# A change to a kernel

A Trainium2 kernel in Tile for eight cores. Each change is traced through the code before it is run; then its result is given, and at the end why.

## The inputs

From the reference program:

~~~python
kernel_name = 'mk_adaln_d1_jaxref_r8_ce9e51'
~~~

The reference program's inputs, by name, type and shape, before any split over the cores:

~~~text
L0_attn_x: bfloat16 [8, 512, 128]
L0_attn_W_in: bfloat16 [256, 128]
L0_attn_W_state: bfloat16 [128, 128]
L0_attn_W_dt: bfloat16 [128, 128]
L0_attn_b_dt: bfloat16 [128]
L0_attn_A_log: bfloat16 [128]
L0_attn_W_C: bfloat16 [128, 128]
L0_attn_D: bfloat16 [128]
L0_attn_W_out: bfloat16 [128, 128]
L0_ffn_Wq: bfloat16 [128, 128]
L0_ffn_bq: bfloat16 [128]
L0_ffn_Wk: bfloat16 [128, 128]
L0_ffn_bk: bfloat16 [128]
L0_ffn_Wv: bfloat16 [128, 128]
L0_ffn_bv: bfloat16 [128]
L0_ffn_Wo: bfloat16 [128, 128]
L0_ffn_bo: bfloat16 [128]
L0_ffn_Wg: bfloat16 [128, 8]
L0_ffn_bg: bfloat16 [8]
L0_ffn_W1: bfloat16 [8, 128, 512]
L0_ffn_b1: bfloat16 [8, 512]
L0_ffn_W2: bfloat16 [8, 512, 128]
L0_ffn_b2: bfloat16 [8, 128]
L0_ffn_g1: bfloat16 [128]
L0_ffn_be1: bfloat16 [128]
L0_ffn_g2: bfloat16 [128]
L0_ffn_be2: bfloat16 [128]
L0_c: bfloat16 [8, 128]
L0_wmod: bfloat16 [128, 768]
~~~

## The kernel

This version passes the check below.

~~~python
import numpy as np
import ml_dtypes
from concourse import mybir
import concourse.bass as bass
BF = mybir.dt.bfloat16
F32 = mybir.dt.float32
I32 = mybir.dt.int32
AX = mybir.AxisListType
ACT = mybir.ActivationFunctionType
ALU = mybir.AluOpType
PE_, ACT_, DVE_ = mybir.EngineType.PE, mybir.EngineType.Activation, mybir.EngineType.DVE
PSUM = bass.MemoryType.PSUM
def input_shard_spec():
    all8 = ("core_a", "core_b", "hbm")
    return {"L0_attn_x": (all8, None, None), "L0_c": (all8, None)}
def _consts():
    ident = np.eye(128, dtype=np.float32)
    hm = (np.arange(128)[:, None] % 32 // 8 == np.arange(4)[None, :]).astype(np.float32)
    sw = np.eye(128, dtype=np.float32)[np.arange(128) ^ 4]
    h16 = (np.arange(128)[:, None] // 8 == np.arange(16)[None, :]).astype(np.float32)
    last = (np.arange(128) == 127).astype(np.float32)[:, None]
    c1 = np.eye(128, dtype=np.float32)
    c1[127, :] = -1.0
    c1[:, 127] = 0.0
    c = np.arange(512)
    tok = (c // 256) * 256 + 2 * (c % 128) + (c % 256) // 128
    i = np.arange(128) % 8
    inv = (1.0 / 10000.0 ** (np.arange(0, 8, 2, dtype=np.float32) / 8)).astype(np.float32)
    ang = tok[None, :].astype(np.float32) * inv[i % 4][:, None]
    cos = np.cos(ang)
    sin = np.sin(ang) * np.where(i < 4, -1.0, 1.0)[:, None]
    guard = np.concatenate([h16 @ h16.T, np.ones((128, 128)), h16], axis=1)
    return (
        guard.astype(ml_dtypes.bfloat16),
        np.concatenate([ident, hm, 1.0 - last, last, c1, sw], axis=1).astype(ml_dtypes.bfloat16),
        np.stack([cos, sin], axis=1).reshape(128, 1024).astype(ml_dtypes.bfloat16),
    )
def kernel(tc, ins, outs):
    nc = tc.nc
    out = outs[0]
    I = ins
    EPS = 1e-5
    SAFE = 75.0
    SPMAX = float(np.log(np.expm1(10.0)))
    c_guard, c_small, c_rope = _consts()
    d_guard = nc.inline_tensor(c_guard, name="cst_guard")
    d_small = nc.inline_tensor(c_small, name="cst_small")
    d_rope = nc.inline_tensor(c_rope, name="cst_rope")
    with (
        tc.sbuf_pool(name="w", bufs=1) as wp,
        tc.sbuf_pool(name="pp", bufs=14) as pp,
        tc.sbuf_pool(name="hp", bufs=3) as hp,
        tc.psum_pool(name="big", bufs=3) as big,
        tc.psum_pool(name="av", bufs=1) as avp,
        tc.psum_pool(name="ms", bufs=1) as ms,
    ):
        def W(shape, dt, name):
            return wp.tile(shape, dt, name=name)
        def chain(shape, dt, name, h):
            return (avp, ms)[h].tile(shape, dt, name=name, tag=("av", "m")[h])
        x_sb = W([128, 2, 2, 128], BF, "x_sb")
        xv = I["L0_attn_x"][0].rearrange("(h p t) d -> p h t d", h=2, p=128)
        cs = W([128, 390], BF, "cs")
        win = W([128, 2, 128], BF, "win")
        wraw = W([128, 3, 128], BF, "wraw")
        wout = W([128, 128], BF, "wout")
        wmod = W([128, 768], BF, "wmod")
        rows = [W([3, 128], BF, "rowsA"), W([4, 128], BF, "rowsB"), W([4, 128], BF, "rowsC")]
        ccol = W([128, 1], BF, "ccol")
        nc.sync.dma_start(x_sb[:, 0], xv[:, 0])
        nc.scalar.dma_start(ccol[:], I["L0_c"][:, :].rearrange("o d -> d o"))
        nc.scalar.dma_start(cs[:], d_small[:, :])
        nc.scalar.preload_act_table_set("natural_log_exp_and_others")
        nc.sync.dma_start(wmod[:], I["L0_wmod"][:, :])
        nc.sync.dma_start(wraw[:, 1], I["L0_attn_W_dt"][:, :])
        nc.sync.dma_start(win[:, 0], I["L0_attn_W_in"][0:128, :])
        nc.sync.dma_start(wraw[:, 0], I["L0_attn_W_state"][:, :])
        nc.sync.dma_start(win[:, 1], I["L0_attn_W_in"][128:256, :])
        nc.sync.dma_start(x_sb[:, 1], xv[:, 1])
        RN = [
            ["L0_attn_b_dt", "L0_attn_A_log", "L0_attn_D"],
            ["L0_ffn_bq", "L0_ffn_bk", "L0_ffn_bv", "L0_ffn_bo"],
            ["L0_ffn_g1", "L0_ffn_be1", "L0_ffn_g2", "L0_ffn_be2"],
        ]
        for k in (0, 2, 1):
            tile_, names = rows[k], RN[k]
            for r, nme in enumerate(names):
                nc.gpsimd.dma_start(tile_[r : r + 1, :], I[nme][:].unsqueeze(0))
        nc.sync.dma_start(wraw[:, 2], I["L0_attn_W_C"][:, :])
        nc.sync.dma_start(wout[:], I["L0_attn_W_out"][:, :])
        wqk = W([128, 2, 128], BF, "wqk")
        nc.sync.dma_start(wqk[:, 1], I["L0_ffn_Wk"][:, :])
        nc.sync.dma_start(wqk[:, 0], I["L0_ffn_Wq"][:, :])
        rope = W([128, 2, 512], BF, "rope")
        nc.sync.dma_start(rope[:], d_rope[:, :].rearrange("p (a b) -> p a b", a=2))
        wv = W([128, 128], BF, "wv")
        nc.sync.dma_start(wv[:], I["L0_ffn_Wv"][:, :])
        wo = W([128, 128], BF, "wo")
        nc.sync.dma_start(wo[:], I["L0_ffn_Wo"][:, :])
        wg = W([128, 8], BF, "wg")
        nc.sync.dma_start(wg[:], I["L0_ffn_Wg"][:, :])
        b2 = W([128, 128], BF, "b2")
        b1p = W([128, 8, 512], BF, "b1p")
        bgp = W([128, 8], BF, "bgp")
        nc.gpsimd.memset(b2[:], 0.0)
        nc.gpsimd.memset(bgp[:], 0.0)
        w1 = W([128, 8, 512], BF, "w1")
        w2 = W([128, 8, 4, 128], BF, "w2")
        for q in range(2):
            nc.sync.dma_start(w1[:, 4 * q : 4 * q + 4], I["L0_ffn_W1"][4 * q : 4 * q + 4].rearrange("e d f -> d e f"))
        for q in range(2):
            nc.sync.dma_start(w2[:, 4 * q : 4 * q + 4], I["L0_ffn_W2"][4 * q : 4 * q + 4].rearrange("e (c p) d -> p e c d", p=128))
        ident = cs[:, 0:128]
        eps_t = W([128, 1], F32, "eps_t")
        nc.vector.memset(eps_t[:], EPS)
        mhalf = W([128, 2], F32, "mhalf")
        nc.vector.memset(mhalf[:], -0.5)
        nc.vector.memset(b1p[:, 0:7], 0.0)
        nc.gpsimd.memset(b1p[:, 7], 0.0)
        def ln_mv(src_aps, nm):
            n = len(src_aps)
            st = W([128, n, 6], F32, nm + "_st")
            mv = W([128, n, 2], F32, nm + "_mv")
            for t, s in enumerate(src_aps):
                nc.vector.bn_stats(st[:, t], s)
            for t in range(n):
                nc.vector.bn_aggr(mv[:, t], st[:, t])
            return mv
        def ln_rstd_act(mv, nm):
            n = mv.shape[1]
            r = W([128, n], F32, nm + "_r")
            lv = W([128, n], F32, nm + "_lv")
            nc.scalar.activation(lv[:], mv[:, :, 1], ACT.Ln, bias=eps_t[:])
            nc.scalar.activation(r[:], lv[:], ACT.Exp, scale=-0.5)
            return r
        def ln_rstd_pool(mv, nm):
            n = mv.shape[1]
            r = W([128, n], F32, nm + "_r")
            lv = W([128, n], F32, nm + "_lv")
            nc.vector.tensor_scalar(lv[:], mv[:, :, 1], EPS, None, ALU.add)
            nc.gpsimd.tensor_tensor(r[:], lv[:], mhalf[:, 0:n], ALU.pow)
            return r
        def ln_stats(src_aps, nm, pool_pow):
            mv = ln_mv(src_aps, nm)
            return mv, (ln_rstd_pool if pool_pow else ln_rstd_act)(mv, nm)
        def clampg(dst, src, n, nm):
            a = W([128, n], F32, nm + "_a")
            nc.vector.scalar_tensor_tensor(a[:], src, -1.0, src, ALU.mult, ALU.max)
            s = W([128, n], F32, nm + "_s")
            nc.vector.tensor_scalar(s[:], src, 0.0, 2.0, ALU.is_ge, ALU.mult)
            nc.vector.tensor_scalar(s[:], s[:], -1.0, None, ALU.add)
            nc.vector.scalar_tensor_tensor(dst, a[:], 0.25, s[:], ALU.max, ALU.mult)
        hT = W([128, 4, 128], BF, "hT")
        h2T = W([128, 4, 128], BF, "h2T")
        qT = W([128, 512], BF, "qT")
        kT = W([128, 512], BF, "kT")
        x2 = W([128, 4, 128], F32, "x2")
        hs = W([128, 512], BF, "hs")
        KM = [W([128, 4, 256], BF, f"KM{h}") for h in range(2)]
        vaug = W([128, 4, 16, 9], BF, "vaug")
        xn = W([128, 4, 128], BF, "xn")
        xn2 = W([128, 4, 128], BF, "xn2")
        sc = W([128, 1], BF, "sc")
        ce = W([128, 2], F32, "ce")
        mod = W([128, 6], F32, "mod")
        ca1 = W([128, 1], F32, "ca1")
        cb1 = W([128, 1], F32, "cb1")
        wT = W([128, 4, 128], BF, "wT")
        A = W([128, 2, 128], BF, "A")
        col = W([128, 11], F32, "col")
        c_bdt, c_alog, c_D, _, _, c_bv, c_bo, c_g1, c_be1, c_g2, c_be2 = [col[:, k : k + 1] for k in range(11)]
        colb = W([128, 3], BF, "colb")
        rt = W([128, 4], F32, "rt")
        nrate = W([128, 1], F32, "nrate")
        hmask = W([128, 6], F32, "hmask")
        woT = W([128, 2, 128], BF, "woT")
        ga = W([128, 1], F32, "ga")
        wos = W([128, 128], BF, "wos")
        wqr = W([128, 2, 128], BF, "wqr")
        MM = W([128, 128], BF, "MM")
        w1p = W([128, 8, 512], BF, "w1p")
        bqr = W([128, 2], F32, "bqr")
        V_ = nc.vector
        S_ = nc.scalar
        T_ = nc.tensor
        def bt(shape, dt, name):
            return big.tile(shape, dt, name=name, tag="b")
        def columns(k):
            n = (3, 4, 4)[k]
            c0 = (0, 3, 7)[k]
            colps = bt([128, n], BF, f"colps{k}")
            T_.transpose(colps[:], rows[k][:], ident[0:n, 0:n])
            V_.tensor_copy(col[:, c0 : c0 + n], colps[:])
            return colps
        def apply_ln(dst, src, mv, r, h):
            for t in range(2):
                V_.tensor_scalar(dst[:, 2 * h + t], src[t], mv[:, t, 0:1], r[:, t : t + 1], ALU.subtract, ALU.mult)
        def transpose2(src, name, h):
            tp = chain([128, 2, 128], BF, f"{name}{h}", h)
            for t in range(2):
                T_.transpose(tp[:, t], src[:, 2 * h + t], ident)
            return tp
        class Half:
            def __init__(self, h):
                self.h = h
                self.sl = slice(256 * h, 256 * h + 256)
            def w(self, nm, dt=F32):
                return W([128, 256], dt, f"{nm}{self.h}")
            def stats1(self):
                self.xs = [x_sb[:, self.h, t] for t in range(2)]
                self.mv = ln_mv(self.xs, f"ln1_{self.h}")
            def rstd1_ln(self):
                self.r = W([128, 2], F32, f"ln1_{self.h}_r")
                self.lv = W([128, 2], F32, f"ln1_{self.h}_lv")
                S_.activation(self.lv[:], self.mv[:, :, 1], ACT.Ln, bias=eps_t[:])
            def rstd1_exp(self):
                S_.activation(self.r[:], self.lv[:], ACT.Exp, scale=-0.5)
            def norm1(self):
                apply_ln(xn, self.xs, self.mv, self.r, self.h)
                self.tp = transpose2(xn, "tp", self.h)
            def modulate1(self):
                dst = hT[:, 2 * self.h : 2 * self.h + 2]
                if self.h == 0:
                    V_.tensor_scalar(dst, self.tp[:], ca1[:], mod[:, 0:1], ALU.mult, ALU.add)
                else:
                    S_.activation(dst, self.tp[:], ACT.Identity, bias=mod[:, 0:1], scale=ca1[:])
                self.pz = bt([128, 4, 256], F32, f"pz{self.h}")
            def mm(self, slot, w_):
                T_.matmul(self.pz[:, slot], lhsT=w_, rhs=hT[:, 2 * self.h : 2 * self.h + 2].rearrange("d t p -> d p t"), start=True, stop=True)
            def xd_(self):
                self.xd = self.w("xd")
                V_.tensor_scalar(self.xd[:], self.pz[:, 0], c_bdt, SPMAX, ALU.add, ALU.min)
            def gs_(self):
                self.gs = self.w("gs", BF)
                V_.tensor_scalar(self.gs[:], self.pz[:, 3], -40.0, None, ALU.max)
            def decay(self, between=None):
                xe = self.w("xe")
                S_.activation(xe[:], self.xd[:], ACT.Exp)
                S_.activation(self.xd[:], xe[:], ACT.Ln, bias=1.0)
                if between:
                    between()
                self.dc = self.w("dc")
                S_.activation(self.dc[:], self.xd[:], ACT.Exp, scale=nrate[:])
            def silu_act(self, k):
                if k == 0:
                    self.sx = [self.w("eg"), self.w("lg"), self.w("sg0", BF)]
                    S_.activation(self.sx[0][:], self.gs[:], ACT.Exp, scale=-1.0)
                elif k == 1:
                    S_.activation(self.sx[1][:], self.sx[0][:], ACT.Ln, bias=1.0)
                else:
                    S_.activation(self.sx[2][:], self.sx[1][:], ACT.Exp, scale=-1.0)
            def silu_mul(self):
                self.sg = self.w("sg", BF)
                V_.tensor_tensor(self.sg[:], self.sx[2][:], self.gs[:], ALU.mult)
            def nb_(self):
                self.nb = self.w("nb")
                V_.scalar_tensor_tensor(self.nb[:], self.dc[:], -1.0, self.pz[:, 2], ALU.add, ALU.mult)
            def scan(self):
                V_.tensor_tensor_scan(hs[:, self.sl], self.dc[:], self.nb[:], 0.0 if self.h == 0 else hs[:, 255:256], ALU.mult, ALU.subtract)
            def py_(self):
                self.py = chain([128, 256], F32, f"py{self.h}", self.h)
                T_.matmul(self.py[:], lhsT=wT[:, 3], rhs=hs[:, self.sl], start=True, stop=True)
            def out_z(self):
                self.z = self.w("z", BF)
                V_.tensor_tensor(self.z[:], self.sg[:], self.py[:], ALU.mult)
            def out_po(self):
                z = self.z
                po = chain([128, 2, 128], F32, f"po{self.h}", self.h)
                zv = z[:].rearrange("d (p t) -> d t p", t=2)
                for t in range(2):
                    T_.matmul(po[:, t], lhsT=hT[:, 2 * self.h + t], rhs=woT[:, 1], start=True, stop=False)
                    T_.matmul(po[:, t], lhsT=zv[:, t], rhs=woT[:, 0], start=False, stop=True)
                self.po = po
            def resid(self):
                h = self.h
                V_.tensor_tensor(x2[:, 2 * h : 2 * h + 2], self.po[:], x_sb[:, h], ALU.add)
                self.x2s = [x2[:, 2 * h + t] for t in range(2)]
                self.mv2 = ln_mv(self.x2s, f"ln2_{h}")
            def rstd2(self):
                self.r2 = (ln_rstd_pool if self.h else ln_rstd_act)(self.mv2, f"ln2_{self.h}")
            def norm2(self):
                h = self.h
                apply_ln(xn2, self.x2s, self.mv2, self.r2, h)
                self.tq = transpose2(xn2, "tq", h)
            def modulate2(self):
                h = self.h
                tq = self.tq
                V_.tensor_scalar(h2T[:, 2 * h : 2 * h + 2], tq[:], cb1[:], mod[:, 3:4], ALU.mult, ALU.add)
            def proj(self, j, pq):
                h2f = h2T[:, 2 * self.h : 2 * self.h + 2].rearrange("p a b -> p (a b)")
                for c, w_ in enumerate((wqk[:, j], wqr[:, j])):
                    T_.matmul(pq[c], lhsT=w_, rhs=h2f, start=True, stop=True)
                setattr(self, f"pq{j}", pq)
                setattr(self, f"e{j}", W([128, 2, 256], BF, f"e{self.h}{j}"))
                setattr(self, f"t{j}", W([128, 2, 256], BF, f"t12{self.h}{j}"))
            def pbias(self, j, c):
                return (col[:, 3 + j : 4 + j], bqr[:, j : j + 1])[c]
            def evac(self, j, c):
                S_.activation(getattr(self, f"e{j}")[:, c], getattr(self, f"pq{j}")[c], ACT.Identity, bias=self.pbias(j, c))
            def turn_sb(self, j, c0, c1):
                V_.tensor_tensor(getattr(self, f"t{j}")[:, c0:c1], getattr(self, f"e{j}")[:, c0:c1], rope[:, c0:c1, self.sl], ALU.mult)
            def turn_ps(self, j, c):
                V_.scalar_tensor_tensor(getattr(self, f"t{j}")[:, c], getattr(self, f"pq{j}")[c], self.pbias(j, c), rope[:, c, self.sl], ALU.add, ALU.mult)
            def turn_sum(self, j):
                t12 = getattr(self, f"t{j}")
                V_.tensor_tensor((qT, kT)[j][:, self.sl], t12[:, 0], t12[:, 1], ALU.add)
            def rotate(self, j):
                for c in range(2):
                    self.turn_ps(j, c)
                self.turn_sum(j)
        H0, H1 = Half(0), Half(1)
        cg = W([128, 272], BF, "cg")
        h16 = W([128, 16], F32, "h16")
        def front():
            H0.stats1()
            S_.activation(ce[:, 0:1], ccol[:], ACT.Exp, scale=-1.0)
            H0.rstd1_ln()
            H0.rstd1_exp()
            V_.tensor_scalar(ce[:, 1:2], ce[:, 0:1], 1.0, None, ALU.add)
            V_.reciprocal(ce[:, 1:2], ce[:, 1:2])
            V_.tensor_tensor(sc[:], ccol[:], ce[:, 1:2], ALU.mult)
            modps = bt([128, 6], F32, "modps")
            for j in range(6):
                T_.matmul(modps[:, j : j + 1], lhsT=wmod[:, 128 * j : 128 * j + 128], rhs=sc[:], start=True, stop=True)
            tps1 = bt([128, 128], BF, "tps1")
            T_.transpose(tps1[:], wraw[:, 1], ident)
            S_.copy(wT[:, 1], tps1[:])
            H0.norm1()
            V_.tensor_copy(mod[:], modps[:])
            V_.tensor_scalar(ca1[:], mod[:, 1:2], 1.0, None, ALU.add)
            H0.modulate1()
            gav = W([128, 2], F32, "gav")
            V_.scalar_tensor_tensor(gav[:, 0:1], mod[:, 2:3], -1.0, mod[:, 2:3], ALU.mult, ALU.max)
            V_.tensor_scalar(gav[:, 1:2], mod[:, 2:3], 0.0, 2.0, ALU.is_ge, ALU.mult)
            aps1 = bt([128, 128], F32, "aps1")
            T_.matmul(aps1[:], lhsT=win[:, 0], rhs=wT[:, 1], start=True, stop=True)
            S_.copy(A[:, 1], aps1[:])
            tps0 = bt([128, 128], BF, "tps0")
            T_.transpose(tps0[:], wraw[:, 0], ident)
            S_.copy(wT[:, 0], tps0[:])
            columns(0)
            V_.tensor_scalar(gav[:, 1:2], gav[:, 1:2], -1.0, None, ALU.add)
            V_.scalar_tensor_tensor(rt[:, 0:1], c_alog, -1.0, c_alog, ALU.mult, ALU.max)
            V_.tensor_scalar(rt[:, 2:3], c_alog, 0.0, 1e-4, ALU.max, ALU.add)
            V_.scalar_tensor_tensor(ga[:], gav[:, 0:1], 0.25, gav[:, 1:2], ALU.max, ALU.mult)
            H0.mm(0, A[:, 1])
            aps0 = bt([128, 128], F32, "aps0")
            T_.matmul(aps0[:], lhsT=win[:, 0], rhs=wT[:, 0], start=True, stop=True)
            S_.activation(rt[:, 1:2], rt[:, 0:1], ACT.Exp, scale=-1.0)
            S_.copy(A[:, 0], aps0[:])
            S_.activation(rt[:, 3:4], rt[:, 1:2], ACT.Ln, bias=1.0)
            tpg = bt([128, 128], BF, "tpg")
            T_.transpose(tpg[:], win[:, 1], ident)
            H0.xd_()
            V_.tensor_copy(wT[:, 2], tpg[:])
            V_.scalar_tensor_tensor(nrate[:], rt[:, 2:3], -1.0, rt[:, 3:4], ALU.mult, ALU.subtract)
            H0.mm(2, A[:, 0])
            H1.stats1()
            H0.decay(H1.rstd1_ln)
            H1.rstd1_exp()
            H0.mm(3, wT[:, 2])
            H0.gs_()
            V_.tensor_copy(hmask[:], cs[:, 128:134])
            tpc = bt([128, 128], BF, "tpc")
            T_.transpose(tpc[:], wraw[:, 2], ident)
            columns(2)
            V_.tensor_scalar(MM[:], cs[:, 134:262], c_g1, None, ALU.mult)
            V_.tensor_copy(wT[:, 3], tpc[:])
            V_.tensor_copy(MM[:, 127:128], c_be1)
            H0.nb_()
            V_.tensor_scalar(wos[:], wout[:], ga[:], None, ALU.mult)
            H0.scan()
            for k in range(3):
                H0.silu_act(k)
            d4 = wqr[:].rearrange("p a (h two f) -> p (a h) two f", two=2, f=4)
            s4 = wqk[:].rearrange("p a (h two f) -> p (a h) two f", two=2, f=4)
            nc.gpsimd.tensor_copy(d4[:, :, 0], s4[:, :, 1])
            nc.gpsimd.tensor_copy(d4[:, :, 1], s4[:, :, 0])
            wops = bt([128, 128], BF, "wops")
            T_.transpose(wops[:], wos[:], ident)
            S_.copy(woT[:, 0], wops[:])
            S_.activation(woT[:, 1], wops[:], ACT.Copy, scale=c_D)
            H0.py_()
            H0.silu_mul()
            H1.norm1()
            H1.modulate1()
            H0.out_z()
            colpsB = columns(1)
            V_.tensor_copy(colb[:], colpsB[:, 0:3])
            H0.out_po()
            V_.tensor_scalar(cb1[:], mod[:, 4:5], 1.0, None, ALU.add)
            H0.resid()
            H1.mm(0, A[:, 1])
            H1.mm(2, A[:, 0])
            H1.mm(3, wT[:, 2])
            bqps = chain([128, 2], F32, "bqps", 1)
            T_.matmul(bqps[:], lhsT=cs[:, 262:390], rhs=colb[:, 0:2], start=True, stop=True)
            wps = [bt([128, 512], F32, "wps"), chain([128, 512], F32, "wps", 1)]
            for e in range(2):
                T_.matmul(wps[e][:], lhsT=MM[:], rhs=w1[:, e], start=True, stop=True)
            H0.rstd2()
            H1.xd_()
            H0.norm2()
            V_.tensor_copy(bqr[:], bqps[:])
            H1.gs_()
            H1.decay()
            H0.modulate2()
            H0.proj(1, [bt([128, 256], F32, f"pk0{c}")[:] for c in range(2)])
            H0.proj(0, [chain([128, 256], F32, f"pq0{c}", c)[:] for c in range(2)])
            H1.nb_()
            V_.tensor_tensor(w1p[:, 0], wps[0][:], b1p[:, 0], ALU.add)
            S_.copy(w1p[:, 1], wps[1][:])
            nc.gpsimd.tensor_tensor(w1p[96:128, 1], w1p[96:128, 1], b1p[96:128, 1], ALU.add)
            H0.evac(1, 0)
            H0.evac(1, 1)
            H0.evac(0, 1)
            H0.turn_ps(0, 0)
            H0.turn_sb(1, 0, 2)
            H0.turn_sb(0, 1, 2)
            H0.turn_sum(1)
            H0.turn_sum(0)
            mask(0, 0)
            for k in range(3):
                H1.silu_act(k)
            H1.scan()
        nc.gpsimd.memset(vaug[:], 1.0)
        nc.sync.dma_start(cg[:], d_guard[:, :])
        nc.sync.dma_start(b2[0:8, :], I["L0_ffn_b2"][:, :])
        nc.sync.dma_start(bgp[127:128, :], I["L0_ffn_bg"][:].unsqueeze(0))
        nc.sync.dma_start(b1p[127:128], I["L0_ffn_b1"][:, :].unsqueeze(0))
        def front_v(h):
            pv = chain([128, 2, 128], F32, f"pv{h}", 0)
            for t in range(2):
                nc.tensor.matmul(pv[:, t], lhsT=h2T[:, 2 * h + t], rhs=wv[:], start=True, stop=True)
            nc.vector.tensor_copy(vaug[:, 2 * h : 2 * h + 2, :, 0:8], pv[:].rearrange("p t (h d) -> p t h d", d=8))
        SCL = float(1.0 / np.sqrt(8.0))
        def mask(kh, hd):
            nc.vector.tensor_scalar(KM[kh][:, hd], kT[:, 256 * kh : 256 * kh + 256], hmask[:, hd : hd + 1], None, ALU.mult)
        def heads(i):
            return [4 * (2 * (i % 2) + a) + i // 2 for a in range(2)]
        def scores(qh, kh, j):
            S = [big.tile([128, 4, 256], F32, name="s", tag="b") for _ in range(2)]
            for k2 in range(2):
                for g in range(4):
                    r = slice(32 * g, 32 * g + 32)
                    nc.tensor.matmul(S[g // 2][:, 2 * (g % 2) + k2], lhsT=KM[kh][r, j, 128 * k2 : 128 * k2 + 128], rhs=qT[r, 256 * qh : 256 * qh + 256], start=True, stop=True)
            for b in range(2):
                P[(qh, kh, 2 * j + b)] = expo(S[b])
        def expo(s):
            p = pp.tile([128, 4, 256], BF, name="p", tag="p")
            nc.scalar.activation(p[:], s[:], ACT.Exp, scale=SCL)
            return p
        P = {}
        av = [avp.tile([128, 2, 16, 9], F32, name=f"av{i}", tag="av") for i in range(2)]
        def avmm(qh, i, P):
            for a in range(2):
                for t in range(2):
                    for kt in range(4):
                        nc.tensor.matmul(
                            av[qh][:, t, heads(i)[a]],
                            lhsT=P[kt // 2][:, 2 * a + kt % 2, 128 * t : 128 * t + 128],
                            rhs=vaug[:, kt, heads(i)[a]],
                            start=(kt == 0),
                            stop=(kt == 3),
                        )
        x1T = W([128, 4, 128], BF, "x1T")
        acc = W([128, 4, 128], F32, "acc")
        comb = W([128, 4, 8], F32, "comb")
        ao = W([128, 4, 128], BF, "ao")
        aoT = W([128, 4, 128], BF, "aoT")
        x1n = W([128, 4, 128], BF, "x1n")
        bo2 = W([128, 1], F32, "bo2")
        h2b = W([128, 4, 128], BF, "h2b")
        MT = W([128, 128], BF, "MT")
        wgp = W([128, 8], BF, "wgp")
        G2 = W([128, 128], F32, "G2")
        B2 = W([128, 128], F32, "B2")
        pps = None
        def prep_post():
            nonlocal pps
            pps = chain([128, 137], F32, "pps", 0)
            nc.tensor.matmul(pps[:, 0:128], lhsT=MM[:], rhs=ident, start=True, stop=True)
            nc.tensor.matmul(pps[:, 128:136], lhsT=MM[:], rhs=wg[:], start=True, stop=True)
            nc.tensor.matmul(pps[:, 136:137], lhsT=wo[:], rhs=colb[:, 2:3], start=True, stop=True)
        def prep_post_evac():
            nc.vector.tensor_copy(MT[:], pps[:, 0:128])
            nc.vector.tensor_tensor(wgp[:], pps[:, 128:136], bgp[:], ALU.add)
            nc.vector.tensor_scalar(bo2[:], pps[:, 136:137], c_bo, None, ALU.add)
        def bias_residual(h):
            for t in (2 * h, 2 * h + 1):
                nc.gpsimd.tensor_scalar(h2b[:, t], h2T[:, t], bo2[:], None, ALU.add)
        def prep_w1(*es):
            wps = [chain([128, 512], F32, "wps", 1 - k) for k in range(len(es))]
            for w_, e in zip(wps, es):
                nc.tensor.matmul(w_[:], lhsT=MM[:], rhs=w1[:, e], start=True, stop=True)
            for w_, e in zip(reversed(wps), reversed(es)):
                nc.vector.tensor_tensor(w1p[:, e], w_[:], b1p[:, e], ALU.add)
        gbr = W([128, 3, 128], F32, "gbr")
        def tail_rows():
            scb = W([128, 128], BF, "scb")
            nc.gpsimd.tensor_copy(scb[:], sc[:].to_broadcast([128, 128]))
            g2b = W([128, 2, 128], BF, "g2b")
            nc.gpsimd.tensor_copy(g2b[:, 0], c_g2.to_broadcast([128, 128]))
            nc.gpsimd.tensor_copy(g2b[:, 1], c_be2.to_broadcast([128, 128]))
            gbp = avp.tile([128, 3, 128], F32, name="gbp", tag="av")
            nc.tensor.matmul(gbp[:, 0], lhsT=scb[:], rhs=wmod[:, 640:768], start=True, stop=True)
            nc.tensor.matmul(gbp[:, 1], lhsT=g2b[:, 0], rhs=ident, start=True, stop=True)
            nc.tensor.matmul(gbp[:, 2], lhsT=g2b[:, 1], rhs=ident, start=True, stop=True)
            return gbp
        def tail_scale():
            gbc = W([128, 128], F32, "gbc")
            clampg(gbc[:], gbr[:, 0], 128, "gb")
            nc.gpsimd.tensor_tensor(G2[:], gbc[:], gbr[:, 1], ALU.mult)
            nc.gpsimd.tensor_tensor(B2[:], gbc[:], gbr[:, 2], ALU.mult)
            for t in range(4):
                nc.gpsimd.tensor_tensor(x2[:, t], x2[:, t], B2[:], ALU.add)
        cbbs = [W([128, 2, 128], BF, f"cbb{i}") for i in range(2)]
        for c_ in cbbs:
            nc.gpsimd.memset(c_[:], 0.0)
        nsafe = W([1, 1], I32, "nsafe")
        use_tm = W([128, 256], mybir.dt.uint16, "use_tm")
        nc.gpsimd.memset(use_tm[:], 0)
        ao_tm = W([128, 4, 128], BF, "ao_tm")
        nc.gpsimd.memset(ao_tm[:], 0.0)
        sq = W([128, 2, 512], BF, "sq")
        def square(j, h):
            src = (kT, qT)[j][:, 256 * h : 256 * h + 256]
            nc.gpsimd.tensor_tensor(sq[:, j, 256 * h : 256 * h + 256], src, src, ALU.mult)
        def guard():
            nc.gpsimd.tensor_copy(h16[:], cg[:, 256:272])
            nmax = W([128, 2], F32, "nmax")
            for j in range(2):
                nps = ms.tile([128, 512], F32, name=f"nps{j}", tag="m")
                nc.tensor.matmul(nps[:], lhsT=cg[:, 0:128], rhs=sq[:, j], start=True, stop=True)
                nc.vector.reduce_max(nmax[:, j : j + 1], nps[:], axis=AX.X)
                yield
            safe = W([128, 1], F32, "safe")
            nc.vector.tensor_tensor(safe[:], nmax[:, 0:1], nmax[:, 1:2], ALU.mult)
            safeb = W([128, 1], BF, "safeb")
            nc.vector.tensor_scalar(safeb[:], safe[:], 8.0 * SAFE * SAFE, None, ALU.is_le)
            yield
            cps = ms.tile([128, 1], F32, name="cps", tag="m")
            nc.tensor.matmul(cps[:], lhsT=cg[:, 128:256], rhs=safeb[:], start=True, stop=True)
            nc.vector.tensor_copy(nsafe[:], cps[0:1, :])
            yield
            yield nc.values_load(nsafe[0:1, 0:1], min_val=0, max_val=128, skip_runtime_bounds_check_because="a count of the 128 partitions")
        def attention_true_max():
            nc.vector.memset(use_tm[:], 1)
            with tc.For_i(0, 16) as hd:
                kh = W([128, 512], BF, "kh")
                nc.vector.tensor_scalar(kh[:], kT[:], h16[:, bass.ds(hd, 1)], None, ALU.mult)
                vh = W([128, 4, 8], BF, "vh")
                nc.vector.tensor_copy(vh[:], vaug[:, :, bass.ds(hd, 1), 0:8].rearrange("p a o d -> p a (o d)"))
                for qt in range(4):
                    sps = ms.tile([128, 512], F32, name=f"sps{qt}", tag="m")
                    nc.tensor.matmul(sps[:], lhsT=qT[:, 128 * qt : 128 * qt + 128], rhs=kh[:], start=True, stop=True)
                    mx = W([128, 3], F32, f"mx{qt}")
                    nc.vector.reduce_max(mx[:, 0:1], sps[:], axis=AX.X)
                    nc.vector.tensor_scalar(mx[:, 1:2], mx[:, 0:1], -SCL, None, ALU.mult)
                    pr = W([128, 4, 128], BF, f"pr{qt}")
                    nc.scalar.activation(pr[:].rearrange("p a b -> p (a b)"), sps[:], ACT.Exp, scale=SCL, bias=mx[:, 1:2], accum_out=mx[:, 2:3])
                    ptp = ms.tile([128, 4, 128], BF, name=f"ptp{qt}", tag="m")
                    for kt in range(4):
                        nc.tensor.transpose(ptp[:, kt], pr[:, kt], ident)
                    prT = W([128, 4, 128], BF, f"prT{qt}")
                    nc.vector.tensor_copy(prT[:], ptp[:])
                    ops = ms.tile([128, 8], F32, name=f"ops{qt}", tag="m")
                    for kt in range(4):
                        nc.tensor.matmul(ops[:], lhsT=prT[:, kt], rhs=vh[:, kt], start=(kt == 0), stop=(kt == 3))
                    nc.vector.reciprocal(mx[:, 0:1], mx[:, 2:3])
                    nc.vector.tensor_scalar(ao_tm[:, qt].rearrange("p (h d) -> p h d", d=8)[:, bass.ds(hd, 1)].rearrange("p o d -> p (o d)"), ops[:], mx[:, 0:1], None, ALU.mult)
        def normalise(i):
            t0 = 2 * i
            rec = W([128, 2, 16], F32, f"rec{i}")
            nc.vector.reciprocal(rec[:], av[i][:, :, :, 8])
            nc.vector.tensor_tensor(
                ao[:, t0 : t0 + 2].rearrange("p t (h d) -> p t h d", d=8),
                av[i][:, :, :, 0:8],
                rec[:].unsqueeze(3).to_broadcast([128, 2, 16, 8]),
                ALU.mult,
            )
            nc.vector.copy_predicated(
                ao[:, t0 : t0 + 2].rearrange("p t d -> p (t d)"),
                use_tm[:],
                ao_tm[:, t0 : t0 + 2].rearrange("p t d -> p (t d)"),
            )
        def post(i):
            t0 = 2 * i
            tpa = ms.tile([128, 2, 128], BF, name=f"tpa{i}", tag="m")
            for t in range(2):
                nc.tensor.transpose(tpa[:, t], ao[:, t0 + t], ident)
            nc.vector.tensor_copy(aoT[:, t0 : t0 + 2], tpa[:])
            yield
            ps = ms.tile([128, 2, 128], F32, name=f"ps{i}", tag="m")
            for t in range(2):
                nc.tensor.matmul(ps[:, t], lhsT=h2b[:, t0 + t], rhs=ident, start=True, stop=False)
                nc.tensor.matmul(ps[:, t], lhsT=aoT[:, t0 + t], rhs=wo[:], start=False, stop=True)
            mv, r = ln_stats([ps[:, t] for t in range(2)], f"ln3_{i}", True)
            for t in range(2):
                nc.vector.tensor_scalar(x1n[:, t0 + t], ps[:, t], mv[:, t, 0:1], r[:, t : t + 1], ALU.subtract, ALU.mult)
            yield
            tpb = ms.tile([128, 2, 128], BF, name=f"tpb{i}", tag="m")
            for t in range(2):
                nc.tensor.transpose(tpb[:, t], x1n[:, t0 + t], ident)
            nc.vector.tensor_scalar(x1T[:, t0 : t0 + 2], tpb[:], hmask[:, 4:5], hmask[:, 5:6], ALU.mult, ALU.add)
            yield
            lg = ms.tile([128, 2, 8], F32, name=f"lg{i}", tag="m")
            for t in range(2):
                nc.tensor.matmul(lg[:, t], lhsT=x1T[:, t0 + t], rhs=wgp[:], start=True, stop=True)
            ls = W([128, 2, 8], F32, f"ls{i}")
            nc.vector.tensor_copy(ls[:], lg[:])
            m8 = W([128, 2, 8], F32, f"m8{i}")
            for t in range(2):
                nc.vector.max(m8[:, t], ls[:, t])
            msum = W([128, 2], F32, f"msum{i}")
            nc.vector.tensor_tensor(msum[:], m8[:, :, 0], m8[:, :, 1], ALU.add)
            mk = W([128, 2, 8], F32, f"mk{i}")
            nc.vector.tensor_tensor(mk[:], ls[:], m8[:, :, 1:2].to_broadcast([128, 2, 8]), ALU.is_ge)
            zz = W([128, 2, 8], F32, f"zz{i}")
            nc.vector.scalar_tensor_tensor(zz[:], ls[:], 2.0, msum[:].unsqueeze(2).to_broadcast([128, 2, 8]), ALU.mult, ALU.subtract)
            yield
            z2 = W([128, 2, 8], F32, f"z2{i}")
            if i == 0:
                nc.scalar.activation(z2[:], zz[:], ACT.Exp, scale=-1.0)
                nc.vector.tensor_scalar(zz[:], z2[:], 1.0, None, ALU.add)
                nc.vector.reciprocal(zz[:], zz[:])
            else:
                nc.scalar.activation(z2[:], zz[:], ACT.Tanh, scale=0.5)
                nc.vector.tensor_scalar(zz[:], z2[:], 0.5, 0.5, ALU.mult, ALU.add)
            nc.vector.tensor_tensor(comb[:, t0 : t0 + 2], mk[:], zz[:], ALU.mult)
            cbb = cbbs[i]
            nc.vector.tensor_copy(cbb[:, :, 0:8], comb[:, t0 : t0 + 2])
            yield
            ctp = ms.tile([128, 2, 128], BF, name=f"ctp{i}", tag="m")
            for t in range(2):
                nc.tensor.transpose(ctp[:, t], cbb[:, t], ident)
            cT = W([128, 2, 128], BF, f"cT{i}")
            nc.vector.tensor_copy(cT[:], ctp[:])
            yield
            pa = ms.tile([128, 2, 128], F32, name=f"pa{i}", tag="m")
            for t in range(2):
                nc.tensor.matmul(pa[:, t], lhsT=x1T[:, t0 + t], rhs=MT[:], start=True, stop=False)
                nc.tensor.matmul(pa[:, t], lhsT=cT[:, t], rhs=b2[:], start=False, stop=True)
            nc.vector.tensor_copy(acc[:, t0 : t0 + 2], pa[:])
        def moe_up(i, e):
            u = big.tile([128, 4, 256], F32, name="u", tag="b")
            xf = x1T[:, 2 * i : 2 * i + 2].rearrange("p a b -> p (a b)")
            for c in range(4):
                nc.tensor.matmul(u[:, c], lhsT=w1p[:, e, 128 * c : 128 * c + 128], rhs=xf, start=True, stop=True)
            hh = hp.tile([128, 4, 256], BF, name="hh", tag="hh")
            nc.scalar.activation(hh[:], u[:], ACT.Gelu)
            return hh
        def moe_down(i, e, hh):
            if e % 2 == 0:
                y = avp.tile([128, 2, 128], F32, name="y", tag="av")
            else:
                y = big.tile([128, 2, 128], F32, name="y", tag="b")
            for t in range(2):
                for c in range(4):
                    nc.tensor.matmul(y[:, t], lhsT=hh[:, c, 128 * t : 128 * t + 128], rhs=w2[:, e, c], start=(c == 0), stop=(c == 3))
            for t in range(2):
                tt = 2 * i + t
                nc.vector.scalar_tensor_tensor(acc[:, tt], y[:, t], comb[:, tt, e : e + 1], acc[:, tt], ALU.mult, ALU.add)
        mine = [W([128, 2, 128], BF, f"mine{i}") for i in range(2)]
        every = [W([128, 8, 256], BF, f"every{i}") for i in range(2)]
        fin = W([128, 4, 128], F32, "fin")
        def final(i):
            t0 = 2 * i
            mv, r = ln_stats([acc[:, t0 + t] for t in range(2)], f"ln4_{i}", True)
            for t in range(2):
                nc.vector.scalar_tensor_tensor(fin[:, t0 + t], acc[:, t0 + t], mv[:, t, 0:1], G2[:], ALU.subtract, ALU.mult)
            for t in range(2):
                nc.vector.scalar_tensor_tensor(mine[i][:, t], fin[:, t0 + t], r[:, t : t + 1], x2[:, t0 + t], ALU.mult, ALU.add)
        U = [(0, 0, j) for j in range(4)] + [(0, 1, j) for j in range(4)] + [(1, kh, j) for j in range(4) for kh in range(2)]
        V = [(i, e) for i in range(2) for e in range(8)]
        HH = {}
        g_post = [post(0), post(1)]
        g_guard = guard()
        def step(g):
            return next(g, None)
        def av_of(p, b):
            qh, kh, j = U[p]
            if kh == 1:
                i = 2 * j + b
                avmm(qh, i, (P[(qh, 0, i)], P[(qh, 1, i)]))
        def slow_path(n_safe):
            with tc.If(n_safe < 128):
                attention_true_max()
        at = {p: [] for p in range(-1, 40)}
        def k1():
            pk = chain([128, 2, 256], F32, "pk1", 1)
            H1.proj(1, [pk[:, c] for c in range(2)])
        def q1():
            pq = chain([128, 2, 256], F32, "pq1", 1)
            H1.proj(0, [pq[:, c] for c in range(2)])
        gbp = []
        at[0] += [
            lambda: mask(0, 1),
            H1.py_,
            lambda: gbp.append(tail_rows()),
            H1.silu_mul,
            H1.out_z,
            lambda: nc.vector.tensor_copy(gbr[:], gbp[0][:]),
            H1.out_po,
            lambda: square(0, 0),
            lambda: square(1, 0),
        ]
        at[1] += [H1.resid, H1.rstd2, lambda: mask(0, 2), lambda: front_v(0), lambda: mask(0, 3)]
        at[2] += [prep_post, H1.norm2, prep_post_evac, H1.modulate2, k1]
        at[3] += [lambda: H1.rotate(1), lambda: mask(1, 0), lambda: front_v(1), lambda: mask(1, 1), q1]
        at[4] += [
            lambda: H1.rotate(0),
            lambda: square(0, 1),
            lambda: square(1, 1),
            lambda: prep_w1(2, 3),
            lambda: mask(1, 2),
            lambda: mask(1, 3),
        ]
        at[6] += [tail_scale, lambda: bias_residual(0), lambda: bias_residual(1)]
        at[9] += [lambda: prep_w1(4, 5)]
        at[15] += [lambda: prep_w1(6)]
        for p in (5, 6, 6, 7):
            at[p].insert(0, lambda: step(g_guard))
        at[8] = [lambda: slow_path(step(g_guard)), lambda: normalise(0)] + at[8]
        for p in (10, 11, 13, 13, 14, 15):
            at[p].append(lambda: step(g_post[0]))
        def attention(lo, hi):
            for p in range(lo, hi):
                qh, kh, j = U[p]
                scores(qh, kh, j)
                if p > 0:
                    av_of(p - 1, 0)
                    av_of(p - 1, 1)
                for fn in at[p]:
                    fn()
        def up(m):
            if m < 16:
                HH[m] = moe_up(*V[m])
        def moe():
            tc.keep_in_program_order(nc.scalar.preload_act_table_set("gelu_and_others"))
            up(0)
            av_of(15, 0)
            up(1)
            av_of(15, 1)
            normalise(1)
            step(g_post[0])
            prep_w1(7)
            up(2)
            for m in range(16):
                moe_down(*V[m], HH.pop(m))
                if m == 7:
                    final(0)
                    exchange(0)
                up(m + 3)
                if m in (0, 1, 3, 4, 5, 6, 7):
                    step(g_post[1])
        with tc.collective(replica_groups=[list(range(8))], shared_outs=[every[0][:], every[1][:]], sems=2) as cc:
            def exchange(i):
                cc.remote_dma_broadcast_einops(every[i][:], mine[i][:].rearrange("p a b -> p (a b)"), remote_sem=cc.sems[i], repeat="R p f -> S p R f")
            def store(i):
                cc.wait_inc(cc.sems[i], 16, acquire=[every[i][:]])
                ov = out[:, 256 * i : 256 * i + 256].rearrange("r (p t) d -> p r (t d)", t=2)
                for q, eng in ((0, nc.sync), (1, nc.scalar)):
                    eng.dma_start(ov[:, 4 * q : 4 * q + 4], every[i][:, 4 * q : 4 * q + 4])
            with tc.manual_schedule(engines={PE_, ACT_, DVE_}):
                front()
                attention(0, 6)
            with tc.manual_schedule(engines={PE_, ACT_}):
                attention(6, 16)
                moe()
            final(1)
            exchange(1)
            store(0)
            store(1)
~~~

## The check

Each version is built for the chip and then run in the instruction-level simulator with its race detector on. The run must end, and the outputs must be finite and agree with the reference within bounds. A version can fail by a data race, a semaphore race, a deadlock, NaN or inf, wrong values, a read of memory that it has not written, or a refusal by the build. The simulator fills memory that was never written with NaN and refuses most reads of bytes that still belong to an earlier tile. Tile gives a tile its slot at its first write; tiles of one tag take their slots in the order in which the code first writes them, while other ready work may be reordered; a deadlock over slots is found when the kernel is built.

## Change 1, to the kernel above

~~~diff
--- before.py
+++ after.py
@@ -108,8 +108,6 @@
         w2 = W([128, 8, 4, 128], BF, "w2")
         for q in range(2):
             nc.sync.dma_start(w1[:, 4 * q : 4 * q + 4], I["L0_ffn_W1"][4 * q : 4 * q + 4].rearrange("e d f -> d e f"))
-        for q in range(2):
-            nc.sync.dma_start(w2[:, 4 * q : 4 * q + 4], I["L0_ffn_W2"][4 * q : 4 * q + 4].rearrange("e (c p) d -> p e c d", p=128))
         ident = cs[:, 0:128]
         eps_t = W([128, 1], F32, "eps_t")
         nc.vector.memset(eps_t[:], EPS)
@@ -311,6 +309,13 @@
         H0, H1 = Half(0), Half(1)
         cg = W([128, 272], BF, "cg")
         h16 = W([128, 16], F32, "h16")
+        nc.gpsimd.memset(vaug[:], 1.0)
+        nc.sync.dma_start(b1p[127:128], I["L0_ffn_b1"][:, :].unsqueeze(0))
+        nc.sync.dma_start(b2[0:8, :], I["L0_ffn_b2"][:, :])
+        nc.sync.dma_start(bgp[127:128, :], I["L0_ffn_bg"][:].unsqueeze(0))
+        nc.sync.dma_start(cg[:], d_guard[:, :])
+        for q in range(2):
+            nc.sync.dma_start(w2[:, 4 * q : 4 * q + 4], I["L0_ffn_W2"][4 * q : 4 * q + 4].rearrange("e (c p) d -> p e c d", p=128))
         def front():
             H0.stats1()
             S_.activation(ce[:, 0:1], ccol[:], ACT.Exp, scale=-1.0)
@@ -399,9 +404,9 @@
             for e in range(2):
                 T_.matmul(wps[e][:], lhsT=MM[:], rhs=w1[:, e], start=True, stop=True)
             H0.rstd2()
+            V_.tensor_copy(bqr[:], bqps[:])
             H1.xd_()
             H0.norm2()
-            V_.tensor_copy(bqr[:], bqps[:])
             H1.gs_()
             H1.decay()
             H0.modulate2()
@@ -423,11 +428,6 @@
             for k in range(3):
                 H1.silu_act(k)
             H1.scan()
-        nc.gpsimd.memset(vaug[:], 1.0)
-        nc.sync.dma_start(cg[:], d_guard[:, :])
-        nc.sync.dma_start(b2[0:8, :], I["L0_ffn_b2"][:, :])
-        nc.sync.dma_start(bgp[127:128, :], I["L0_ffn_bg"][:].unsqueeze(0))
-        nc.sync.dma_start(b1p[127:128], I["L0_ffn_b1"][:, :].unsqueeze(0))
         def front_v(h):
             pv = chain([128, 2, 128], F32, f"pv{h}", 0)
             for t in range(2):
@@ -438,7 +438,7 @@
             nc.vector.tensor_scalar(KM[kh][:, hd], kT[:, 256 * kh : 256 * kh + 256], hmask[:, hd : hd + 1], None, ALU.mult)
         def heads(i):
             return [4 * (2 * (i % 2) + a) + i // 2 for a in range(2)]
-        def scores(qh, kh, j):
+        def scores(qh, kh, j, between=None):
             S = [big.tile([128, 4, 256], F32, name="s", tag="b") for _ in range(2)]
             for k2 in range(2):
                 for g in range(4):
@@ -446,6 +446,8 @@
                     nc.tensor.matmul(S[g // 2][:, 2 * (g % 2) + k2], lhsT=KM[kh][r, j, 128 * k2 : 128 * k2 + 128], rhs=qT[r, 256 * qh : 256 * qh + 256], start=True, stop=True)
             for b in range(2):
                 P[(qh, kh, 2 * j + b)] = expo(S[b])
+                if between and b == 0:
+                    between()
         def expo(s):
             p = pp.tile([128, 4, 256], BF, name="p", tag="p")
             nc.scalar.activation(p[:], s[:], ACT.Exp, scale=SCL)
@@ -586,25 +588,28 @@
             )
         def post(i):
             t0 = 2 * i
-            tpa = ms.tile([128, 2, 128], BF, name=f"tpa{i}", tag="m")
+            def pt(shape, dt, name):
+                return big.tile(shape, dt, name=name, tag="b") if i else ms.tile(shape, dt, name=name, tag="m")
+            tpa = pt([128, 2, 128], BF, name=f"tpa{i}")
             for t in range(2):
                 nc.tensor.transpose(tpa[:, t], ao[:, t0 + t], ident)
             nc.vector.tensor_copy(aoT[:, t0 : t0 + 2], tpa[:])
             yield
-            ps = ms.tile([128, 2, 128], F32, name=f"ps{i}", tag="m")
+            ps = pt([128, 2, 128], F32, name=f"ps{i}")
             for t in range(2):
                 nc.tensor.matmul(ps[:, t], lhsT=h2b[:, t0 + t], rhs=ident, start=True, stop=False)
                 nc.tensor.matmul(ps[:, t], lhsT=aoT[:, t0 + t], rhs=wo[:], start=False, stop=True)
             mv, r = ln_stats([ps[:, t] for t in range(2)], f"ln3_{i}", True)
+            yield
             for t in range(2):
                 nc.vector.tensor_scalar(x1n[:, t0 + t], ps[:, t], mv[:, t, 0:1], r[:, t : t + 1], ALU.subtract, ALU.mult)
             yield
-            tpb = ms.tile([128, 2, 128], BF, name=f"tpb{i}", tag="m")
+            tpb = pt([128, 2, 128], BF, name=f"tpb{i}")
             for t in range(2):
                 nc.tensor.transpose(tpb[:, t], x1n[:, t0 + t], ident)
             nc.vector.tensor_scalar(x1T[:, t0 : t0 + 2], tpb[:], hmask[:, 4:5], hmask[:, 5:6], ALU.mult, ALU.add)
             yield
-            lg = ms.tile([128, 2, 8], F32, name=f"lg{i}", tag="m")
+            lg = pt([128, 2, 8], F32, name=f"lg{i}")
             for t in range(2):
                 nc.tensor.matmul(lg[:, t], lhsT=x1T[:, t0 + t], rhs=wgp[:], start=True, stop=True)
             ls = W([128, 2, 8], F32, f"ls{i}")
@@ -631,13 +636,13 @@
             cbb = cbbs[i]
             nc.vector.tensor_copy(cbb[:, :, 0:8], comb[:, t0 : t0 + 2])
             yield
-            ctp = ms.tile([128, 2, 128], BF, name=f"ctp{i}", tag="m")
+            ctp = pt([128, 2, 128], BF, name=f"ctp{i}")
             for t in range(2):
                 nc.tensor.transpose(ctp[:, t], cbb[:, t], ident)
             cT = W([128, 2, 128], BF, f"cT{i}")
             nc.vector.tensor_copy(cT[:], ctp[:])
             yield
-            pa = ms.tile([128, 2, 128], F32, name=f"pa{i}", tag="m")
+            pa = pt([128, 2, 128], F32, name=f"pa{i}")
             for t in range(2):
                 nc.tensor.matmul(pa[:, t], lhsT=x1T[:, t0 + t], rhs=MT[:], start=True, stop=False)
                 nc.tensor.matmul(pa[:, t], lhsT=cT[:, t], rhs=b2[:], start=False, stop=True)
@@ -647,14 +652,14 @@
             xf = x1T[:, 2 * i : 2 * i + 2].rearrange("p a b -> p (a b)")
             for c in range(4):
                 nc.tensor.matmul(u[:, c], lhsT=w1p[:, e, 128 * c : 128 * c + 128], rhs=xf, start=True, stop=True)
+            if (i, e) == V[-1]:
+                U_last.append(u)
+                return last_expert(15)
             hh = hp.tile([128, 4, 256], BF, name="hh", tag="hh")
             nc.scalar.activation(hh[:], u[:], ACT.Gelu)
             return hh
         def moe_down(i, e, hh):
-            if e % 2 == 0:
-                y = avp.tile([128, 2, 128], F32, name="y", tag="av")
-            else:
-                y = big.tile([128, 2, 128], F32, name="y", tag="b")
+            y = chain([128, 2, 128], F32, "y", e % 2)
             for t in range(2):
                 for c in range(4):
                     nc.tensor.matmul(y[:, t], lhsT=hh[:, c, 128 * t : 128 * t + 128], rhs=w2[:, e, c], start=(c == 0), stop=(c == 3))
@@ -667,13 +672,35 @@
         def final(i):
             t0 = 2 * i
             mv, r = ln_stats([acc[:, t0 + t] for t in range(2)], f"ln4_{i}", True)
+            yield
             for t in range(2):
                 nc.vector.scalar_tensor_tensor(fin[:, t0 + t], acc[:, t0 + t], mv[:, t, 0:1], G2[:], ALU.subtract, ALU.mult)
             for t in range(2):
                 nc.vector.scalar_tensor_tensor(mine[i][:, t], fin[:, t0 + t], r[:, t : t + 1], x2[:, t0 + t], ALU.mult, ALU.add)
+        def last_expert(m):
+            i, e = V[m]
+            u = U_last[0]
+            hh = hp.tile([128, 4, 256], BF, name="hh", tag="hh")
+            for t in range(2):
+                nc.scalar.activation(hh[:, :, 128 * t : 128 * t + 128], u[:, :, 128 * t : 128 * t + 128], ACT.Gelu)
+            S_.preload_act_table_set("natural_log_exp_and_others")
+            return hh
+        def last_down(hh):
+            for t in range(2):
+                tt = 2 + t
+                y = chain([128, 128], F32, f"yl{t}", t)
+                for c in range(4):
+                    nc.tensor.matmul(y[:], lhsT=hh[:, c, 128 * t : 128 * t + 128], rhs=w2[:, 7, c], start=(c == 0), stop=(c == 3))
+                nc.vector.scalar_tensor_tensor(acc[:, tt], y[:], comb[:, tt, 7:8], acc[:, tt], ALU.mult, ALU.add)
+                mv = ln_mv([acc[:, tt]], f"ln4_1{t}")
+                r = (ln_rstd_act if t else ln_rstd_pool)(mv, f"ln4_1{t}")
+                nc.vector.scalar_tensor_tensor(fin[:, tt], acc[:, tt], mv[:, 0, 0:1], G2[:], ALU.subtract, ALU.mult)
+                nc.vector.scalar_tensor_tensor(mine[1][:, t], fin[:, tt], r[:, 0:1], x2[:, tt], ALU.mult, ALU.add)
+                exchange_tile(t)
         U = [(0, 0, j) for j in range(4)] + [(0, 1, j) for j in range(4)] + [(1, kh, j) for j in range(4) for kh in range(2)]
         V = [(i, e) for i in range(2) for e in range(8)]
         HH = {}
+        U_last = []
         g_post = [post(0), post(1)]
         g_guard = guard()
         def step(g):
@@ -718,16 +745,18 @@
         ]
         at[6] += [tail_scale, lambda: bias_residual(0), lambda: bias_residual(1)]
         at[9] += [lambda: prep_w1(4, 5)]
-        at[15] += [lambda: prep_w1(6)]
+        at[10] += [lambda: prep_w1(6)]
+        at[12] += [lambda: prep_w1(7)]
         for p in (5, 6, 6, 7):
             at[p].insert(0, lambda: step(g_guard))
         at[8] = [lambda: slow_path(step(g_guard)), lambda: normalise(0)] + at[8]
-        for p in (10, 11, 13, 13, 14, 15):
+        for p in (10, 11, 12, 13, 13, 15):
             at[p].append(lambda: step(g_post[0]))
+        mid = {14: lambda: step(g_post[0])}
         def attention(lo, hi):
             for p in range(lo, hi):
                 qh, kh, j = U[p]
-                scores(qh, kh, j)
+                scores(qh, kh, j, mid.get(p))
                 if p > 0:
                     av_of(p - 1, 0)
                     av_of(p - 1, 1)
@@ -739,36 +768,39 @@
         def moe():
             tc.keep_in_program_order(nc.scalar.preload_act_table_set("gelu_and_others"))
             up(0)
+            up(1)
             av_of(15, 0)
-            up(1)
             av_of(15, 1)
+            step(g_post[0])
             normalise(1)
-            step(g_post[0])
-            prep_w1(7)
             up(2)
-            for m in range(16):
+            step(g_post[1])
+            for m in range(15):
                 moe_down(*V[m], HH.pop(m))
+                if m in (0, 2, 3, 4, 5, 6, 7):
+                    step(g_post[1])
                 if m == 7:
-                    final(0)
+                    step(g_final)
+                if m == 8:
+                    step(g_final)
                     exchange(0)
                 up(m + 3)
-                if m in (0, 1, 3, 4, 5, 6, 7):
-                    step(g_post[1])
-        with tc.collective(replica_groups=[list(range(8))], shared_outs=[every[0][:], every[1][:]], sems=2) as cc:
+            last_down(HH.pop(15))
+        g_final = final(0)
+        with tc.collective(replica_groups=[list(range(8))], shared_outs=[every[0][:], every[1][:]], sems=3) as cc:
             def exchange(i):
                 cc.remote_dma_broadcast_einops(every[i][:], mine[i][:].rearrange("p a b -> p (a b)"), remote_sem=cc.sems[i], repeat="R p f -> S p R f")
+            def exchange_tile(t):
+                cc.remote_dma_broadcast_einops(every[1][:, :, 128 * t : 128 * t + 128], mine[1][:, t], remote_sem=cc.sems[1 + t], repeat="R p f -> S p R f")
             def store(i):
-                cc.wait_inc(cc.sems[i], 16, acquire=[every[i][:]])
+                for q in ((0,), (1, 2))[i]:
+                    cc.wait_inc(cc.sems[q], 16, acquire=[every[i][:]])
                 ov = out[:, 256 * i : 256 * i + 256].rearrange("r (p t) d -> p r (t d)", t=2)
                 for q, eng in ((0, nc.sync), (1, nc.scalar)):
                     eng.dma_start(ov[:, 4 * q : 4 * q + 4], every[i][:, 4 * q : 4 * q + 4])
-            with tc.manual_schedule(engines={PE_, ACT_, DVE_}):
+            with tc.manual_schedule(engines={PE_, ACT_, DVE_, mybir.EngineType.Pool}):
                 front()
-                attention(0, 6)
-            with tc.manual_schedule(engines={PE_, ACT_}):
-                attention(6, 16)
+                attention(0, 16)
                 moe()
-            final(1)
-            exchange(1)
             store(0)
             store(1)
~~~

### Trace

**1. The diff, hunk by hunk.**
- The `w2` loads move below `h16`. The `vaug` memset and the `b1p`, `b2`, `bgp`, `cg` DMAs move there from below `front`.
- `bqr` is copied from `bqps` (tag "m") before `H1.xd_()` and `H0.norm2()`.
- `scores` gains `between`, called after the first `expo`.
- `post(1)` takes PSUM from tag "b"; `post(0)` stays on "m". A new `yield` splits the `ps` statistics from the `x1n` writes.
- `moe_up` sends the last expert to `last_expert`; `moe_down` puts odd `y` on "m" rather than "b".
- `final` becomes a generator; `last_expert`, `last_down` and `U_last` are new.
- `prep_w1(6)` moves to `at[10]` and `prep_w1(7)` to `at[12]`. The `g_post[0]` steps are now at 10, 11, 12, 13, 13, 15, plus `mid` at 14.
- `moe()` is reordered, with 15 loop trips and then `last_down`.
- Three semaphores replace two, and `exchange_tile` is new.
- One manual schedule over PE, ACT, DVE and Pool covers `front`, `attention(0, 16)` and `moe`.

**2. Moved loads.** Could a DMA into row 127 of `b1p` be overwritten by a memset? The memsets `nc.vector.memset(b1p[:, 0:7], 0.0)` and `nc.gpsimd.memset(b1p[:, 7], 0.0)` still come earlier in the code, as do those of `b2` and `bgp`, so the tracked write order is memset, then DMA. `cg` and `vaug` are declared above the new place. `w2` is first read in `moe_down`.

**3. `bqr`.** `bqps` and then `wps[1]` share the single "m" slot. PE waits at `wps[1]` for the DVE copy of `bqps`. That copy now sits right after `H0.rstd2()`, whose h=0 form is activations. `bqps` itself needs `colb`, copied earlier on DVE. No cycle.

**4. Steps of `post(0)`.** With the added yield there are eight: (1) `tpa`, `aoT`; (2) `ps`, `ln_stats`; (3) `x1n`; (4) `tpb`, `x1T`; (5) `lg` to `zz`; (6) `z2`, `comb`, `cbb`; (7) `ctp`, `cT`; (8) `pa`, `acc`. The calls are 10:1, 11:2, 12:3, 13:4 and 5, 14 (mid):6, 15:7, and in `moe()` 8. The count agrees, and `acc[:, 0:2]` is written before `moe_down` of m=0.

**5. Tag "m" across those steps.** The pool is `tc.psum_pool(name="ms", bufs=1)`, so the tag has one slot. The `ps` tile is now read in two separate steps: by `bn_stats` at p=11, and by `nc.vector.tensor_scalar(x1n[:, t0 + t], ps[:, t], ...)` at p=12. Is any other "m" tile first written between those two?

The list for p=12 is built by `at[12] += [lambda: prep_w1(7)]`, and only afterwards does `for p in (10, 11, 12, 13, 13, 15): at[p].append(lambda: step(g_post[0]))` run. So `at[12]` is [`prep_w1(7)`, step 3], and `for fn in at[p]` calls them in that order. `prep_w1(7)` has one expert, so k=0 and `chain([128, 512], F32, "wps", 1 - k)` gives index 1: pool `ms`, tag "m". The answer is yes: `wps` comes between `ps` and the last read of `ps`.

**6. The machine at p=12.**
- PE: the matmul `lhsT=MM[:], rhs=w1[:, 7]` into `wps` needs the "m" slot. That slot belongs to `ps` until all its accessors are done, including the two `x1n` operations.
- DVE order in the code: first `nc.vector.tensor_tensor(w1p[:, 7], w_[:], b1p[:, 7], ALU.add)`, which reads `wps`, and then the two `x1n` operations, which read `ps`.

The matmul waits for `x1n`; `x1n` stands behind the `w1p` add on DVE; the add waits for the matmul.

Can DVE take `x1n` first? `attention(0, 16)` now lies inside `tc.manual_schedule(engines={PE_, ACT_, DVE_, ...Pool})`, so DVE keeps code order. Before the change p=6 to 15 ran under `{PE_, ACT_}` only, so DVE was free, and no yield separated the statistics from `x1n`. The Trainium skill says VectorE's queue is strict FIFO, so the engine cannot get round it at run time either. Nor can the slots swap: tiles of one tag are first written in code order, and `ps` comes at p=11. A second slot does not exist, since `bufs=1`. The cycle is closed on every schedule, and it involves only slots.

**7. The neighbouring placements.** At p=10, `prep_w1(6)` precedes step 1; `wps` is evacuated before `tpa` is first written, and no "m" tile stays open. At p=13, `tpb` is fully read before `lg`. At p=14 step 6 uses no PSUM. At p=15 `ctp` opens and closes. Only p=12 crosses a live tile.

**8. Tag "av".** `av1` is first written at p=10 by `av_of(9)` and lives until `normalise(1)`. `prep_w1(4, 5)` at p=9 uses "av" before that, and `prep_w1(6)` and `prep_w1(7)` do not use it. The first `y` on "av" is at m=0, after `normalise(1)`.

**9. `post(1)` on tag "b".** There are three slots. Its `ps1` opens at m=0 (step 2) and is read at m=2 (step 3); between them `up(3)` and `up(4)` take the other slots, each released by its Gelu. `hp` has three buffers, and `up(3)` follows `moe_down` of m=0, so `hh` has room. Calls: one before the loop, then m=0, 2 to 7: eight. Step 4 is at m=3, before `up(8)` at m=5; step 6, at m=5, writes `comb` before m=8.

**10. Tail and semaphores.** `final(0)` is stepped at m=7 and m=8, after `acc[:, 0:2]` took expert 7. `up(15)` runs at m=12 and is the last Gelu, so the table preload after it takes nothing from a later one. `last_down` writes both halves of `mine[1]`, each sent on its own semaphore, `cc.sems[1 + t]`; `store(1)` waits on 1 and 2 for 16 each. How much `remote_dma_broadcast_einops` adds per call is not printed, but the passing code waits 16 for one broadcast too, and each semaphore here carries one.

**11. Weighing.** The remaining places showed no fault. The cycle of step 6 is certain and independent of data or timing, and a deadlock over slots is met when the kernel is built, before any simulation. The forecast is a deadlock around `ps0`, the `wps` of `prep_w1(7)`, and DVE's fixed order at p=12.

Verdict before the run: it deadlocks (chance of passing: 4 in 100).

### Result

The version deadlocked.

~~~text
concourse.bass_interp.DeadlockException: Deadlock detected!
Tile wps_1075 (needed by I-1076, InstMatmult from kernel.py::497) is waiting for a slot of tag 'm' of pool 'ms' (bufs=1); all of that tag's slots are held by ps0_1014.
If the tiles on a line above must be live at the same time, raise bufs= for their tag or give some of them another tag.
Core 0, ins I-1077, InstTensorTensor from kernel.py::499 deadlocked waiting for instruction I-1076, InstMatmult from kernel.py::497 to complete in instruction I-1077
Core 0, ins I-1078, InstTensorScalarPtr from kernel.py::605 deadlocked waiting for instruction I-1077, InstTensorTensor from kernel.py::499 to start in instruction I-1078
Core 0, ins I-1079, InstTensorScalarPtr from kernel.py::605 deadlocked waiting for instruction I-1078, InstTensorScalarPtr from kernel.py::605 to start in instruction I-1079
Core 0, ins I-1082, InstMatmult from kernel.py::446 deadlocked waiting for instruction I-1076, InstMatmult from kernel.py::497 to start in instruction I-1082
Core 0, ins I-1083, InstMatmult from kernel.py::446 deadlocked waiting for instruction I-1082, InstMatmult from kernel.py::446 to start in instruction I-1083
Core 0, ins I-1084, InstMatmult from kernel.py::446 deadlocked waiting for instruction I-1083, InstMatmult from kernel.py::446 to start in instruction I-1084
Core 0, ins I-1086, InstMatmult from kernel.py::446 deadlocked waiting for instruction I-10
~~~

## Trying a fix

Steps 5 and 6 found it: `wps_1075` of `prep_w1(7)` (I-1076) wants the "m" slot held by `ps0_1014`, whose `x1n` readers I-1078 and I-1079 stand behind add I-1077 on DVE. Queueing `prep_w1(7)` after step 3 at p=12 frees it. The message is cut.

~~~diff
--- before.py
+++ after.py
@@ -747,5 +747,4 @@
         at[9] += [lambda: prep_w1(4, 5)]
         at[10] += [lambda: prep_w1(6)]
-        at[12] += [lambda: prep_w1(7)]
         for p in (5, 6, 6, 7):
             at[p].insert(0, lambda: step(g_guard))
@@ -753,4 +752,5 @@
         for p in (10, 11, 12, 13, 13, 15):
             at[p].append(lambda: step(g_post[0]))
+        at[12] += [lambda: prep_w1(7)]
         mid = {14: lambda: step(g_post[0])}
         def attention(lo, hi):
~~~

At p=12 both `x1n` operations now come first, so `ps0` frees the single "m" slot; `wps` then opens and is read before `tpb0` at p=13. No other "m" tile is crossed, and no tile or byte is added. What remains is a fault that the build deadlock hid, in the Pool order, the `post(1)` tiles on tag "b", or the split broadcast with three semaphores. None shows in the code, so a pass is likely. Chance of passing: 84 in 100.

The patched version passed the check.

The run confirms that, with `prep_w1(7)` queued behind step 3 at p=12, the version builds and passes; it was not run on a chip. The patch cures the fault and adds no more order than the one slot needs. It gives up placing `prep_w1(7)` ahead of `x1n`: its matmul, and PE's work behind it, wait for those reads. By the code, the end of `at[14]`, with no "m" tile open, is another place; that was not run. No run tested a hunk alone.

## Why change 1 failed

The rule that decides it is in the code and the message: a one-slot tag cannot take a new tile while the earlier tile's last reader stands, in an engine's fixed order, behind the new tile's reader. Before the change no `yield` separated the statistics from `x1n`, `prep_w1(7)` stood in `moe()` after the last `step(g_post[0])`, and DVE was outside the manual schedule from p=6.

On a chip. The build stops while the instructions are being ordered, so no program exists and nothing reaches a chip.

The trace in hindsight. The forecast before the first run was right. Steps 5 and 6 decided it, and their findings hold: step 5 found `wps` between the two uses of `ps0`, and step 6 closed the cycle through DVE's fixed order. Only step 6's closing words, that the cycle "involves only slots", are wrong: of its three waits one is for the slot, one is for data (the add on the matmul) and one is DVE's order (`x1n` behind the add).

Step 10 left open what one broadcast adds. Each of eight senders adds 2, 16 in all, so the waits of 16 on `cc.sems[1]` and `cc.sems[2]` fit.

The trace named no second fault, and the run of the patched version showed none. That run bears out steps 2, 3 and 7 to 10 as far as the check reaches.

To carry over. When a tile of a one-slot tag is still read in a later step, write out the call lists in the order in which they are built and check that its last read does not stand, in an engine's fixed order, behind work that needs the next tile of that tag.
